# A change to a kernel

A Trainium2 kernel in raw Bass. Each change is traced through the code before it is run; then its result is given, and at the end why.

## The kernel

This version passes the check below. Parts that the changes do not touch are left out, as marked.

~~~python
from contextlib import ExitStack
import numpy as np
import concourse.bass as bass
from concourse import mybir
F32 = mybir.dt.float32
BF16 = mybir.dt.bfloat16
I32 = mybir.dt.int32
U32 = mybir.dt.uint32
ALU = mybir.AluOpType
ACT = mybir.ActivationFunctionType
AX = mybir.AxisListType.X
P = 128
B = 8
SEQ = 256
T = SEQ + 1
C = 256
HEADS = 16
D = C // HEADS
NS = 64
KC = C // P
TILES = 2 + B * SEQ // P
PARTS = 6
KS = PARTS * D
# ... lines 24 to 27 left out
SLOT_TILES = 24
SLOTS = SLOT_TILES * P
ROW = 2 * C + 1
NEG = -1.0e30
NO_ROW = 1 << 20
AB, AA = 64, 4
CH = 4
HC = 32
def constants():
# ... lines 37 to 51 left out
    valid = np.ones((P, TILES))
# ... lines 53 to 55 left out
    cols["prefer"] = np.tile(E - np.arange(E), (P, TILES))
    cols["full"] = np.tile(P * np.arange(TILES - 1), (P, E))
    cols["tile_no"] = np.tile(np.repeat(np.arange(SLOT_TILES), E), (P, 1))
    restart = np.ones((P, E, TILES))
# ... lines 60 to 62 left out
    for k, v in cols.items():
        at[k] = (off, v.shape[1])
        off += v.shape[1]
# ... lines 66 to 76 left out
    for k, v in halfs.items():
        atb[k] = (off, v.shape[1])
        off += v.shape[1]
    tableb = np.concatenate(list(halfs.values()), 1).astype(np.float32)
    out_row = np.full((P, TILES), NO_ROW)
    out_row[:B, 0] = np.arange(B) * T
    for b in range(B):
        for j in range(2):
            out_row[:, 2 + 2 * b + j] = b * T + 1 + j * P + p
    return table, at, tableb, atb, out_row.astype(np.int32)
def after(eng, semaphore, value):
    if not (isinstance(value, int) and value <= 0):
        eng.wait_ge(semaphore, value)
def col(x, n=1):
    return slice(x, x + n) if isinstance(x, int) else bass.ds(x, n)
def over(ap, axis, n):
    v = ap.unsqueeze(axis)
    shape = list(v.shape)
    shape[axis] = n
    return v.broadcast_to(shape)
class Layer:
    def __init__(self, name, causal):
        self.name, self.causal = name, causal
# ... lines 100 to 102 left out
def bass_vit_tower(nc, A, out, at, atb, n_table, n_tableb):
    ctx = ExitStack()
    with ctx:
        def sb(name, shape, dt=F32, where=None):
            return (where or ctx).enter_context(nc.sbuf_tensor(name, shape, dt))
        def sem(name):
            return ctx.enter_context(nc.semaphore(name))
# ... lines 110 to 114 left out
        x_seq = nc.dram_tensor("x_seq", [B, SEQ, C], F32, kind="Internal").ap()
        v_cls = [nc.dram_tensor(f"v_cls{n}", [B, C], F32, kind="Internal").ap() for n in range(2)]
        x_sorted = nc.dram_tensor("x_sorted", [SLOTS, ROW], F32, kind="Internal").ap()
        rows = sb("rows", [P, TILES, ROW])
        rows_i = rows[:, :, :].bitcast(I32)
        table = sb("table", [P, n_table])
        w1a = sb("w1a", [P, E, F])
        gate_in = sb("gate_in", [P, KC, E])
        lnv = sb("lnv", [P, 3 * C + E])
        stat3 = sb("stat3", [P, 2, 6])
        mv3 = sb("mv3", [P, 2, 2])
        ve3 = sb("ve3", [P, 2, 1])
        rstd3 = sb("rstd3", [P, 2, 1])
        half = sb("half", [P, 2])
        def tab(name, parts=P):
            o, n = at[name]
            return table[0:parts, o:o + n]
        ident = tab("ident")
        tok = ExitStack()
        zin = sb("zin", [P, 5, P], F32, tok)
        cin = sb("cin", [P, 2, B, P], F32, tok)
        zp = sb("zp", [P, 2, 8, P], F32, tok)
        zn = sb("zn", [P, 6, P], F32, tok)
        hre = [sb(f"hre{n}", [P, HC, AB], F32, tok) for n in range(2)]
        him = [sb(f"him{n}", [P, HC, AB], F32, tok) for n in range(2)]
        gre = [sb(f"gre{n}", [P, HC, AA, B], F32, tok) for n in range(2)]
# ... lines 141 to 147 stand in the diff
        pad = rows[:, 2, :]
        tok.close()
        att = ExitStack()
        tableb = sb("tableb", [P, n_tableb], BF16, att)
        def tabb(name, parts=P):
            o, n = atb[name]
            return tableb[0:parts, o:o + n]
        identb = tabb("identb")
        wqkv = sb("wqkv", [P, KC, 3 * C], F32, att)
        wout = sb("wout", [P, KC, C], F32, att)
        vecs = sb("vecs", [P, 3 * C + 2 * C], F32, att)
        QT = [sb(f"QT{n}", [KS, HEADS, T], BF16, att) for n in range(2)]
        KT = [sb(f"KT{n}", [KS, HEADS, T], BF16, att) for n in range(2)]
        QTc = sb("QTc", [KS, HEADS, B], BF16, att)
        KTc = sb("KTc", [KS, HEADS, B], BF16, att)
        QZ = sb("QZ", [KS, HEADS, 31], BF16, att)
        KZ = sb("KZ", [KS, HEADS, 31], BF16, att)
# ... lines 165 to 170 stand in the diff
        rstd = sb("rstd", [P, 2, 1], F32, att)
        stat2 = sb("stat2", [P, 2, 6], F32, att)
        mv2 = sb("mv2", [P, 2, 2], F32, att)
        ve2 = sb("ve2", [P, 2, 1], F32, att)
# ... lines 175 to 194 stand in the diff
        OTc = sb("OTc", [P, GROUPS, B], F32, att)
# ... lines 196 to 205 stand in the diff
        w2 = sb("w2", [P, E, FC, C], F32, moe)
        b1t = sb("b1t", [P, E, FC], F32, moe)
        b2r = sb("b2r", [P, E, C], F32, moe)
        GP = 3
        gn = [sb(f"gn{n}", [P, 2, C], F32, moe) for n in range(GP)]
        gT = [sb(f"gT{n}", [P, 4, P], F32, moe) for n in range(GP)]
        lg = sb("lg", [P, TILES, E], F32, moe)
        lmax = sb("lmax", [P, TILES], F32, moe)
        lc = sb("lc", [P, TILES, E], F32, moe)
        oh = sb("oh", [P, TILES, E], F32, moe)
        tot = sb("tot", [P, E, TILES], F32, moe)
        cum = sb("cum", [P, E, TILES], F32, moe)
        nt = sb("nt", [P, E], F32, moe)
        big = sb("big", [P, E * (TILES - 1)], F32, moe)
        ct = sb("ct", [P, E], F32, moe)
        base = sb("base", [P, E], F32, moe)
        slotf = sb("slotf", [P, TILES], F32, moe)
        slot = sb("slot", [P, TILES], U32, moe)
        exf = sb("exf", [P, SLOT_TILES, E], F32, moe)
        exr = sb("exr", [P, SLOT_TILES], F32, moe)
        ex = sb("ex", [P, SLOT_TILES], I32, moe)
        XB = 4
        xst = [rows[:, n, :] for n in range(XB)]
        yo = [rows[:, 4 + n // 2, (n % 2) * C:(n % 2 + 1) * C] for n in range(XB)]
        midT = [rows[:, 6 + 2 * n:8 + 2 * n, 0:512].rearrange(
            "p t (k q) -> p t k q", q=P) for n in range(2)]
        w1s = [rows[:, 10 + 4 * n:14 + 4 * n, 0:512] for n in range(2)]
        xT = [sb(f"xT{n}", [P, KC, P], F32, moe) for n in range(2)]
        in_tab = sem("in_tab"); in_z = sem("in_z"); in_cls = sem("in_cls")
        in_ln = sem("in_ln"); in_w1 = sem("in_w1"); in_w2 = sem("in_w2"); in_moe = sem("in_moe"); in_tabb = sem("in_tabb")
        filled = sem("filled"); pad_stored = sem("pad_stored")
# ... lines 237 to 243 stand in the diff
            L = Layer(name, causal)
            L.in_w = sem(name + "_in_w"); L.in_vec = sem(name + "_in_vec"); L.stat = sem(name + "_stat")
            L.mv = sem(name + "_mv"); L.rstd = sem(name + "_rstd"); L.hn = sem(name + "_hn")
            L.hnT_ps = sem(name + "_hnT_ps"); L.hnT = sem(name + "_hnT"); L.kq_ps = sem(name + "_kq_ps")
            L.qk = sem(name + "_qk"); L.v_ps = sem(name + "_v_ps"); L.v = sem(name + "_v"); L.va = sem(name + "_va")
            L.parts = sem(name + "_parts"); L.rest = sem(name + "_rest")
            L.kt_ps = sem(name + "_kt_ps"); L.qt_ps = sem(name + "_qt_ps"); L.kt = sem(name + "_kt")
            L.qt = sem(name + "_qt"); L.cls = sem(name + "_cls"); L.col0 = sem(name + "_col0")
            L.sq_ps = sem(name + "_sq_ps")
            L.mx = sem(name + "_mx"); L.ms = sem(name + "_ms"); L.scq_ps = sem(name + "_scq_ps")
            L.mc = sem(name + "_mc"); L.m3_ps = sem(name + "_m3_ps"); L.m3 = sem(name + "_m3")
            L.sck_ps = sem(name + "_sck_ps"); L.ec = sem(name + "_ec"); L.vb = sem(name + "_vb")
            L.st_ps = sem(name + "_st_ps"); L.exp = sem(name + "_exp"); L.pv = sem(name + "_pv")
            L.ot_raw = sem(name + "_ot_raw"); L.to_ps = sem(name + "_to_ps"); L.on = sem(name + "_on")
            L.onT_ps = sem(name + "_onT_ps"); L.onT = sem(name + "_onT"); L.otc = sem(name + "_otc")
            L.pj_ps = sem(name + "_pj_ps"); L.h = sem(name + "_h"); L.v_out = sem(name + "_v_out")
            L.vc = sem(name + "_vc")
            if causal:
                L.rc = sem(name + "_rc"); L.turn = sem(name + "_turn"); L.root = sem(name + "_root")
            else:
                L.ck_ps = sem(name + "_ck_ps"); L.ck = sem(name + "_ck")
                L.stat_a = sem(name + "_stat_a"); L.mv_a = sem(name + "_mv_a"); L.rstd_a = sem(name + "_rstd_a")
                L.x2 = sem(name + "_x2"); L.hb = sem(name + "_hb")
            layers.append(L)
        r_stat = sem("r_stat"); r_mv = sem("r_mv"); r_rstd = sem("r_rstd")
        r_res = sem("r_res"); r_hn = sem("r_hn"); r_hb = sem("r_hb"); r_gn = sem("r_gn")
        r_gT_ps = sem("r_gT_ps"); r_gT = sem("r_gT"); r_lg_ps = sem("r_lg_ps"); r_lg = sem("r_lg")
        r_step = sem("r_step"); r_cnt_ps = sem("r_cnt_ps"); r_slot = sem("r_slot")
        r_ex = sem("r_ex"); sorted_out = sem("sorted_out")
        m_x = [sem(f"m_x{n}") for n in range(XB)]
        m_xT_ps = sem("m_xT_ps"); m_xT = sem("m_xT"); m_w = sem("m_w")
        m_midT_ps = sem("m_midT_ps"); m_midT = sem("m_midT"); m_y_ps = sem("m_y_ps"); m_yb = sem("m_yb")
        m_yo = sem("m_yo")
        m_out = [sem(f"m_out{n}") for n in range(XB)]
# ... lines 278 to 283 stand in the diff
            sp.dma_start(zin[:, :, :], A["z_in"]).then_inc(in_z, 16)
            sp.dma_start(cin[:, :, :, :], A["c_in"]).then_inc(in_z, 16)
            sp.dma_start(table[:, :], A["table"]).then_inc(in_tab, 16)
            sp.wait_ge(filled, 3)
            for n in range(SLOT_TILES):
                sp.dma_start(x_sorted[n * P:(n + 1) * P, :], pad).then_inc(pad_stored, 16)
            sp.wait_ge(pad_stored, 16 * SLOT_TILES)
            sp.dma_start(rows_i[:, :, 2 * C:ROW], A["out_row"].unsqueeze(2), allow_slow_non_contiguous=True).then_inc(in_cls, 16)
            sp.dma_start(rows[0:B, 0, C:2 * C], A["cls"]).then_inc(in_cls, 16)
            sp.dma_start(lnv[:, :], A["lnv"]).then_inc(in_ln, 16)
# ... lines 294 to 311 stand in the diff
                    sp.wait_ge(layers[0].h, B + 1)
# ... lines 313 to 318 stand in the diff
                sp.dma_start(VC[:, :, :], v_cls[n].rearrange("b (h d) -> h b d", d=D)).then_inc(L.vc, 16)
            L = layers[1]
            sp.wait_ge(L.h, B + 1)
            sp.wait_ge(L.otc, B)
            sp.dma_start(b1t[:, :, :], A["b1t"]).then_inc(in_moe, 16)
            sp.dma_start(b2r[:, :, :], A["b2r"]).then_inc(in_moe, 16)
            for e in range(E):
                sp.dma_start(w1b[:, e, :], A["w1"][e, P:C, :]).then_inc(in_w1, 16)
            for e in range(E):
                sp.dma_start(w2[:, e, :, :], A["w2"][e].rearrange("(k p) f -> p k f", p=P)).then_inc(in_w2, 16)
            sp.wait_ge(sorted_out, 16 * (TILES - 1))
            for n in range(XB):
                sp.dma_start(xst[n], x_sorted[n * P:(n + 1) * P, :]).then_inc(m_x[n], 16)
            with sp.Fori(1, SLOT_TILES // XB) as m:
                for n in range(XB):
                    sp.wait_ge(m_out[n], 16 * m)
                    sp.dma_start(xst[n], x_sorted[bass.ds((XB * m + n) * P, P), :]).then_inc(m_x[n], 16)
        def bank(n):
            return {4: bank4, 5: bank5, 6: bank6, 7: bank7}[n]
        def tile_x(c, j):
            return rows[:, col(2 * c + j), C:2 * C].rearrange("p o f -> p (o f)")
        def tile_n(c, j):
            return rows[:, col(2 * c + j), 0:C].rearrange("p o f -> p (o f)")
# ... lines 342 to 347 left out
        def score_t_ps(L, h, i):
            if L.causal:
                return psT[:, h % 4, i * SEQ:i * SEQ + SEQ - i * P]
            return psT[:, 2 * (h % 2) + i, 0:T]
        def weights(L, h, i):
            if L.causal:
                return PT[h % NPT][:, :, :].rearrange("p i q -> p (i q)")[:, i * SEQ:i * SEQ + SEQ - i * P]
            return PT[h % NPT][:, i, 0:T]
        def expert_tiles(eng, one):
            for n in range(XB):
                one(eng, 0, n)
            with eng.Fori(1, SLOT_TILES // XB - 1) as m:
                for n in range(XB):
                    one(eng, m, n)
            for n in range(XB):
                one(eng, SLOT_TILES // XB - 1, n)
        def expert_of(eng, s):
            return eng.value_load(ex[0:1, col(s)], min_val=0, max_val=E - 1)
# ... lines 366 to 385 left out
        def pe_stacks(pe, L, c, steps=range(4)):
            for s in steps:
                j, h0 = s // 2, 8 * (s % 2)
                for q, (st, ps, out_sem, used) in enumerate(((KSt, bank5, L.kt_ps, L.kt), (QSt, bank6, L.qt_ps, L.qt))):
# ... lines 390 to 395 left out
                    for n in range(8):
                        mm = pe.transpose(pv[0:KS, n * P:(n + 1) * P],
                                          st[:, j, h0 + n, :, :].rearrange("p a d -> p (a d)"), identb)
                    mm.then_inc(out_sem, 1)
        def pe_scores(pe, L, c, buf, h):
# ... lines 401 to 404 left out
            for j in range(2):
                if h >= 2 and j == 0:
                    pe.wait_ge(L.mx, 32 * (c - 1) + 2 * (h - 1))
                keys = slice(0, 1 + (j + 1) * P) if L.causal else slice(1, T)
# ... lines 409 to 422 left out
        def pe_class_queries(pe, L, c, buf):
            pe.wait_ge(L.mx, 32 * c)
            n = 1 if L.causal else T
# ... lines 426 to 429 left out
        def pe_turn_maxima(pe, L, c):
            pe.wait_ge(L.ms, 4 * c)
            pv = bank6[:, :].bitcast(BF16)
            for j in range(2):
                mm = pe.transpose(pv[0:KS, j * P:(j + 1) * P], MS[:, j, :, :].rearrange("p a h -> p (a h)"), identb)
            mm.then_inc(L.m3_ps, 1)
        def pe_class_keys(pe, L, c, buf):
# ... lines 437 to 439 left out
            for h in range(HEADS):
                pe.matmul(bank7[0:HEADS, 0:T], KZ[:, h, HEADS - 1 - h:2 * HEADS - 1 - h], QT[buf][:, h, :],
                          start=(h == 0), stop=False)
            pe.matmul(bank7[0:HEADS, 0:T], tabb("selc", KS), M3[buf][:, :], start=False, stop=True).then_inc(L.sck_ps, 1)
        def pe_scores_t(pe, L, c, buf, h):
            n = HEADS * (c - 1) + h
            after(pe, L.exp, n - 3 if L.causal else n - 1)
            for i in range(2):
                ps = score_t_ps(L, h, i)
                q0 = q_from(L, i)
                pe.matmul(ps, KT[buf][:, h, 1 + i * P:1 + (i + 1) * P], QT[buf][:, h, q0:T],
# ... lines 451 to 454 left out
                mm = pe.matmul(ps, tabb("sel", KS)[:, h * P:(h + 1) * P], M3[buf][:, q0:T],
                               start=False, stop=True, skip_group_check=True)
            mm.then_inc(L.st_ps, 1)
        def pe_values(pe, L, c, buf, g):
# ... lines 459 to 463 left out
            pe.matmul(bank4[:, 0:T], VB[:, 4 * g:4 * g + 4, :].rearrange("p h d -> p (h d)"), EC[:, :],
                      start=True, stop=False, skip_group_check=True)
            pe.wait_ge(L.exp, HEADS * (c - 1) + 4 * g + 4)
            for i in range(2):
                q0 = q_from(L, i)
                for k in range(4):
                    h = 4 * g + k
                    mm = pe.matmul(bank4[32 * k:32 * k + 32, q0:T], VA[buf][:, i, h, :], weights(L, h, i),
# ... lines 472 to 503 left out
        def pe_round(pe, L, k, buf, value=True, score=True, front=True, back=True):
            if value:
                pe.wait_ge(L.v, min(k + 2, B + 1) if isinstance(k, int) else k + 2)
# ... lines 507 to 562 left out
        def rounds(eng, L, one):
            one(eng, L, 0, 0, value=False, back=False)
            one(eng, L, 1, 1, back=False)
            with eng.Fori(0, 2) as m:
                one(eng, L, 2 * m + 2, 0)
                one(eng, L, 2 * m + 3, 1)
            one(eng, L, 6, 0)
            one(eng, L, 7, 1, front=False)
            one(eng, L, 8, 0, front=False, score=False)
            one(eng, L, 9, 1, front=False, score=False, value=False)
# ... lines 573 to 592 left out
        def pe_routing(pe):
            pe.wait_ge(in_ln, 32)
            with pe.Fori(0, TILES // 2 // GP) as m:
# ... lines 596 to 612 left out
            pe.matmul(bank5[:, 0:TILES * E], tab("before"), flat, start=True, stop=True)
            pe.matmul(bank6[:, 0:TILES * E], tab("ones"), flat, start=True, stop=True).then_inc(r_cnt_ps, 1)
# ... lines 615 to 639 left out
        def pe_expert_tile(pe, m, n):
            s = XB * m + n
            if not (isinstance(s, int) and s == SLOT_TILES - 1):
                pe_sorted_turn(pe, m + (n + 1) // XB, (n + 1) % XB)
            pe_hidden(pe, s, n)
            if not (isinstance(s, int) and s == 0):
                pe_result(pe, s - 1, (n - 1) % XB)
        def pe_experts(pe):
# ... lines 648 to 653 left out
            pe_result(pe, SLOT_TILES - 1, XB - 1)
# ... lines 655 to 662 left out
                if j == 0:
                    after(act, L.turn, 14 * c)
                act.activation(qk[:, j, :], bank7[:, :], ACT.Copy).then_inc(L.qk, 1)
        def act_v(act, L, c):
            if L.causal:
                act.wait_ge(L.v_ps, c + 1)
                after(act, L.va, c)
                if isinstance(c, int) and c == 1:
                    act.wait_ge(L.v_out, 16)
                act.activation(vt[:, :, :].rearrange("p j f -> p (j f)"), bank7[:, :], ACT.Copy).then_inc(L.v, 1)
        def act_square(act, L, c):
            if L.causal:
                act.wait_ge(L.turn, 14 * c + 3)
                act.activation(yb[:, :, :], ya[:, :, :], ACT.Square).then_inc(L.root, 1)
        def act_root(act, L, c):
            if L.causal:
                act.wait_ge(L.turn, 14 * c + 5)
                act.activation(root0[:, :], msq[:, :], ACT.Ln).then_inc(L.root, 1)
                act.wait_ge(L.root, 3 * c + 2)
                act.activation(root0[:, :], root0[:, :], ACT.Exp, scale=-0.5).then_inc(L.root, 1)
        def act_high(act, L, c, kq):
            if kq == 0:
# ... lines 685 to 690 stand in the diff
            st = (KSt, QSt)[kq]
            act.wait_ge(L.rest, 8 * c + kq + 1)
            act.activation(st[:, :, :, 3 if kq == 0 else 1, :], heads_of(yb, kq), ACT.Copy).then_inc(L.parts, 1)
        def act_stacks(act, L, c, buf, steps=range(4)):
            for s in steps:
                j, h0 = s // 2, 8 * (s % 2)
                act.wait_ge(L.kt_ps, 4 * c + s + 1)
                if s == 0:
                    after(act, L.st_ps, HEADS * (c - 2))
                    if isinstance(c, int) and c == 2:
                        act.wait_ge(L.cls, 2)
                act.activation(KT[buf][:, h0:h0 + 8, 1 + j * P:1 + (j + 1) * P],
                               bank5[:, :].bitcast(BF16)[0:KS, :].rearrange("p (h q) -> p h q", q=P),
                               ACT.Copy).then_inc(L.kt, 1)
        def act_maxima(act, L, c, buf):
            act.wait_ge(L.m3_ps, c)
            after(act, L.st_ps, HEADS * (c - 2))
            act.activation(M3[buf][:, 1:T], bank6[:, :].bitcast(BF16)[0:KS, 0:SEQ], ACT.Copy).then_inc(L.m3, 1)
        def act_exp(act, L, c, h):
            n = HEADS * (c - 1) + h
            act.wait_ge(L.st_ps, n + 1)
# ... lines 712 to 715 left out
            else:
                e = act.activation(PT[h % NPT][:, :, :], psT[:, 2 * (h % 2):2 * (h % 2) + 2, 0:T], ACT.Exp)
            e.then_inc(L.exp, 1)
        def act_out(act, L, c, g):
# ... lines 720 to 722 left out
            act.activation(OT[:, g, :], bank4[:, 0:T], ACT.Copy).then_inc(L.ot_raw, 1)
# ... lines 724 to 739 left out
        def act_round(act, L, k, buf, value=True, score=True, front=True, back=True):
            if value:
                act.wait_ge(L.sck_ps, k)
                after(act, L.pv, GROUPS * (k - 1))
                act.activation(EC[0:HEADS, :], bank7[0:HEADS, 0:T], ACT.Exp).then_inc(L.ec, 1)
# ... lines 745 to 793 left out
        def tok_operands(q, kind, width, k):
# ... lines 795 to 797 left out
            if kind == "g0":
# ... lines 799 to 801 left out
                return x, y, o, lambda t: t[:, 0:B * HC].rearrange("p (c j g) -> p c j g", c=B, j=4)
            zz = lambda n: pick(zn[:, k, :] if n == 2 else zp[:, n, k, :])
            if kind in ("g1", "g2"):
                w = B if kind == "g1" else 2 * B
# ... lines 806 to 810 left out
            else:
                w = width
# ... lines 813 to 817 left out
            return x, y, o, lambda t: t[:, 0:HC * w].rearrange("p (j g b) -> p j g b", j=4, g=8)
# ... lines 819 to 851 left out
        def dve_v(dve, L, c):
            if not L.causal:
                dve.wait_ge(L.v_ps, c + 1)
                after(dve, L.va, c)
                if isinstance(c, int) and c == 1:
                    dve.wait_ge(L.v_out, 16)
                dve.tensor_tensor(vt[:, :, :], bank7[:, :].rearrange("p (j f) -> p j f", j=2),
                                  over(vecs[:, 2 * C:3 * C], 1, 2), ALU.add).then_inc(L.v, 1)
        def rope_table(name, c, d0, d1):
            first = 0 if isinstance(c, int) and c == 0 else 1
# ... lines 862 to 872 left out
        def dve_squares(dve, L, c):
            if L.causal:
# ... lines 875 to 877 left out
                dve.tensor_scalar(msq[:, :], ss[:, :], 1.0 / D, 1e-18, ALU.mult, ALU.max).then_inc(L.turn, 1)
        def dve_scale(dve, L, c):
            if L.causal:
                k = 14 * c
                dve.wait_ge(L.root, 3 * c + 3)
                dve.tensor_tensor(tmp[:, :], root0[:, :], root0[:, :], ALU.mult).then_inc(L.turn, 1)
                dve.wait_ge(L.turn, k + 6)
                dve.tensor_tensor(tmp[:, :], tmp[:, :], msq[:, :], ALU.mult).then_inc(L.turn, 1)
                dve.wait_ge(L.turn, k + 7)
                dve.tensor_scalar(tmp[:, :], tmp[:, :], -0.5, 1.5, ALU.mult, ALU.add).then_inc(L.turn, 1)
                dve.wait_ge(L.turn, k + 8)
                dve.tensor_tensor(tmp[:, :], tmp[:, :], root0[:, :], ALU.mult).then_inc(L.turn, 1)
                dve.wait_ge(L.turn, k + 9)
                dve.scalar_tensor_tensor(tmp[:, :], ss[:, :], 1.0 / D, tmp[:, :], ALU.mult, ALU.mult).then_inc(L.turn, 1)
                dve.wait_ge(L.turn, k + 10)
                dve.tensor_scalar(tmp[:, :], tmp[:, :], 1e-6, None, ALU.add).then_inc(L.turn, 1)
                dve.wait_ge(L.turn, k + 11)
                dve.reciprocal(ss[:, :], tmp[:, :]).then_inc(L.turn, 1)
# ... lines 896 to 917 left out
        def dve_stacks(dve, L, c, buf, steps=range(4)):
            for s in steps:
                j, h0 = s // 2, 8 * (s % 2)
                dve.wait_ge(L.qt_ps, 4 * c + s + 1)
                if s == 0:
                    after(dve, L.st_ps, HEADS * (c - 2))
                    if isinstance(c, int) and c == 2:
                        dve.wait_ge(L.cls, 2)
                dve.tensor_copy(QT[buf][:, h0:h0 + 8, 1 + j * P:1 + (j + 1) * P],
                                bank6[:, :].bitcast(BF16)[0:KS, :].rearrange("p (h q) -> p h q", q=P)).then_inc(L.qt, 1)
        def dve_max(dve, L, c, h):
            dve.wait_ge(L.sq_ps, 32 * (c - 1) + 2 * h + 2)
            if L.causal:
                for j in range(2):
                    dve.tensor_reduce(NM[:, j, h:h + 1], score_ps(L, h, j), AX, ALU.max, negate=True).then_inc(L.mx, 1)
            else:
                dve.tensor_reduce(NM[:, :, h:h + 1], bank(5 + h % 2)[:, :].rearrange("p (j q) -> p j q", j=2),
                                  AX, ALU.max, negate=True).then_inc(L.mx, 2)
        def dve_maxima(dve, L, c):
            dve.wait_ge(L.mx, 32 * c)
            after(dve, L.m3_ps, c - 1)
            if not L.causal:
                dve.wait_ge(L.ck_ps, c)
                dve.scalar_tensor_tensor(NM[:, :, :], bank7[:, 0:2 * HEADS].rearrange("p (j h) -> p j h", j=2), -1.0,
                                         NM[:, :, :], ALU.mult, ALU.min).then_inc(L.ck, 1)
                dve.wait_ge(L.ck, c)
            ms = [MS[:, :, k, 0:HEADS] for k in range(3)]
            dve.tensor_copy(ms[0], NM[:, :, :]).then_inc(L.ms, 1)
            dve.wait_ge(L.ms, 4 * (c - 1) + 1)
            dve.tensor_tensor(NR[:, :, :], NM[:, :, :], ms[0], ALU.subtract).then_inc(L.ms, 1)
            dve.wait_ge(L.ms, 4 * (c - 1) + 2)
            dve.tensor_copy(ms[1], NR[:, :, :]).then_inc(L.ms, 1)
            dve.wait_ge(L.ms, 4 * (c - 1) + 3)
            dve.tensor_tensor(ms[2], NR[:, :, :], ms[1], ALU.subtract).then_inc(L.ms, 1)
        def dve_class_maxima(dve, L, c, buf):
            n = 1 if L.causal else T
# ... lines 954 to 956 left out
            dve.tensor_reduce(NMC[:, :], bank5[0:HEADS, 0:n], AX, ALU.max, negate=True).then_inc(L.mc, 1)
            dve.wait_ge(L.mc, k + 1)
            dve.tensor_copy(M3[buf][0:HEADS, 0:1], NMC[:, :]).then_inc(L.mc, 1)
            dve.wait_ge(L.mc, k + 2)
            dve.tensor_tensor(NRC[:, :], NMC[:, :], M3[buf][0:HEADS, 0:1], ALU.subtract).then_inc(L.mc, 1)
            dve.wait_ge(L.mc, k + 3)
            dve.tensor_copy(MC[:, :], NRC[:, :]).then_inc(L.mc, 1)
            dve.wait_ge(L.mc, k + 4)
            dve.tensor_copy(M3[buf][32:32 + HEADS, 0:1], MC[:, :]).then_inc(L.mc, 1)
            dve.tensor_tensor(M3[buf][64:64 + HEADS, 0:1], NRC[:, :], MC[:, :], ALU.subtract).then_inc(L.mc, 1)
        def dve_out(dve, L, c, j, parts=P):
# ... lines 968 to 976 left out
        def dve_add(dve, L, c):
            o = C if L.causal else 0
            dve.wait_ge(L.pj_ps, c)
            t = rows[:, col(2 * c, 2), o:o + C]
            dve.tensor_tensor(t, t, bank7[:, :].rearrange("p (j f) -> p j f", j=2), ALU.add).then_inc(L.h, 1)
        def dve_second(dve, L, n):
            if not L.causal:
                c = 0 if isinstance(n, int) and n == B else n + 1
                dve.wait_ge(r_res, 2 * n + 1)
                dve_norm_stats(dve, n, lambda j: tile_n(c, j), stat3, mv3, r_stat, r_mv)
        def dve_second_out(dve, L, n):
            if not L.causal:
                c = 0 if isinstance(n, int) and n == B else n + 1
# ... lines 990 to 1007 left out
        def dve_round(dve, L, k, buf, value=True, score=True, front=True, back=True):
# ... lines 1009 to 1029 left out
                    dve_squares(dve, L, k + 2)
                if front and h == L.s_square + 3:
                    dve_scale(dve, L, k + 2)
                if back and h == L.s_out + 5:
                    dve_add(dve, L, k - 1)
                if back and h == 9:
                    dve_second(dve, L, k - 2)
                if back and h == 12:
                    dve_second_out(dve, L, k - 2)
                if score and h == 13:
                    dve_maxima(dve, L, k + 1)
                if score and h == 14:
                    dve_class_maxima(dve, L, k + 1, 1 - buf)
                if front and h in (L.s_high + 1, L.s_high + 2):
                    dve_rest(dve, L, k + 2, h - L.s_high - 1)
                if front and h == 15:
                    dve_low(dve, L, k + 2)
        def dve_attention(dve, L):
            dve.wait_ge(L.in_vec, 16)
            if not L.causal:
                dve.wait_ge(L.in_w, 32)
                dve.tensor_scalar(wqkv[:, :, C:2 * C], wqkv[:, :, C:2 * C], D ** -0.5, None, ALU.mult).then_inc(cleared, 1)
# ... lines 1052 to 1057 stand in the diff
            dve.wait_ge(L.pj_ps, B + 1)
            o = C if L.causal else 0
            dve.tensor_tensor(rows[0:B, 0, o:o + C], rows[0:B, 0, o:o + C], bank7[0:B, 0:C], ALU.add).then_inc(L.h, 1)
            dve.wait_ge(L.h, B + 1)
            dve_second(dve, L, B)
            dve_second_out(dve, L, B)
        def dve_routing(dve):
            with dve.Fori(0, TILES // 2 // GP) as m:
                for n in range(GP):
                    dve.wait_ge(r_lg_ps, GP * m + n + 1)
                    dve.tensor_tensor(lg[:, bass.ds(2 * (GP * m + n), 2), :], psT[:, n, 0:2 * E].rearrange("p (j e) -> p j e", e=E),
                                      over(lnv[:, 3 * C:3 * C + E], 1, 2), ALU.add).then_inc(r_lg, 1)
            n_r = [0]
            def step(ins):
                ins.then_inc(r_step, 1)
                n_r[0] += 1
                dve.wait_ge(r_step, n_r[0])
            dve.wait_ge(r_lg, TILES // 2)
            step(dve.tensor_reduce(lmax[:, :], lg[:, :, :], AX, ALU.max))
            step(dve.tensor_tensor(lc[:, :, :], lg[:, :, :], over(lmax[:, :], 2, E), ALU.is_equal))
            step(dve.tensor_tensor(lc[:, :, :], lc[:, :, :], tab("prefer").rearrange("p (t e) -> p t e", e=E), ALU.mult))
            step(dve.tensor_reduce(lmax[:, :], lc[:, :, :], AX, ALU.max))
# ... lines 1080 to 1083 left out
            step(dve.tensor_copy(tot[:, :, :], bank6[:, 0:TILES * E].rearrange("p (t e) -> p e t", e=E)))
# ... lines 1085 to 1087 left out
            step(dve.tensor_tensor(bigv, over(cum[:, :, TILES - 1], 2, TILES - 1),
# ... lines 1089 to 1094 left out
            step(dve.tensor_tensor(tot[:, :, :], tot[:, :, :], over(base[:, :], 2, TILES), ALU.add))
            step(dve.tensor_tensor(lc[:, :, :], bank5[:, 0:TILES * E].rearrange("p (t e) -> p t e", e=E),
# ... lines 1097 to 1100 left out
            step(dve.tensor_tensor(exf[:, :, :], over(ct[:, :], 1, SLOT_TILES),
# ... lines 1102 to 1112 left out
        def dve_expert_tile(dve, m, n):
# ... lines 1114 to 1121 left out
            if not (isinstance(s, int) and s == 0):
                dve_result(dve, s - 1, (n - 1) % XB)
        def dve_experts(dve):
            dve.wait_ge(in_moe, 32)
            expert_tiles(dve, dve_expert_tile)
            dve_result(dve, SLOT_TILES - 1, XB - 1)
# ... lines 1128 to 1157 left out
        def pool_values(pool, L, c, buf):
# ... lines 1159 to 1161 left out
            pool.tensor_copy(VA[buf][:, :, :, 0:D], by_head(vt)).then_inc(L.va, 1)
# ... lines 1163 to 1169 left out
        def pool_second(pool, L, n):
            if not L.causal:
                c = 0 if isinstance(n, int) and n == B else n + 1
                pool.wait_ge(L.h, n + 1)
                settle(pool)
                n2, x2 = rows[:, col(2 * c, 2), 0:C], rows[:, col(2 * c, 2), C:2 * C]
# ... lines 1176 to 1195 left out
        def pool_round(pool, L, k, buf, value=True, score=True, front=True, back=True):
# ... lines 1197 to 1232 left out
        def pool_scatter(pool):
            pool.wait_ge(r_slot, 1)
            pool.wait_ge(r_res, TILES)
            pool.wait_ge(in_cls, 32)
            pool.wait_ge(pad_stored, 16 * SLOT_TILES)
            for t in range(TILES):
                if t != 1:
                    n = B if t == 0 else P
                    pool.indirect_dma_start(out=x_sorted, out_offset=bass.IndirectOffsetOnAxis(ap=slot[0:n, t:t + 1], axis=0),
                                            in_=rows[0:n, t, :], in_offset=None).then_inc(sorted_out, 16)
            with pool.Fori(0, SLOT_TILES // XB) as m:
                for n in range(XB):
                    pool.wait_ge(m_yo, XB * m + n + 1)
                    settle(pool)
                    pool.indirect_dma_start(
                        out=out.rearrange("b t f -> (b t) f"),
                        out_offset=bass.IndirectOffsetOnAxis(ap=xst[n].bitcast(U32)[:, 2 * C:ROW], axis=0),
                        in_=yo[n], in_offset=None, bounds_check=B * T - 1, oob_is_err=False,
                    ).then_inc(m_out[n], 16)
            for n in range(XB):
                pool.wait_ge(m_out[n], 16 * (SLOT_TILES // XB))
        @block.tensor
        def _(pe):
            pe.wait_ge(in_tab, 16)
            for q in range(CH):
                pe.wait_ge(z_done, q + 1)
                pe.wait_ge(zi_done, q + 1)
                for n in range(2):
                    ps = bank5 if n == 0 else bank6
                    if q:
                        pe.wait_ge(x_sb, 2 * (q - 1) + n + 1)
                    v = ps[:, :].rearrange("p (g b) -> p g b", b=AB)
                    lo, hi = n * 64, n * 64 + 64
                    for g in range(8):
                        for part, (gg, hh) in enumerate(((gre, hre), (gim, him))):
                            for j in range(4):
                                r = 8 * j + g
                                mm = pe.matmul(v[32 * j:32 * j + 32, g, :],
                                               gg[q % 2][lo:hi, r, :, :].rearrange("p a c -> p (a c)"),
                                               hh[q % 2][lo:hi, r, :], start=(part == 0), stop=(part == 1),
                                               skip_group_check=True)
                    mm.then_inc(x_ps, 1)
            for L in layers:
                pe_attention(pe, L)
            pe_routing(pe)
            pe_experts(pe)
        @block.scalar
        def _(act):
            act.wait_ge(in_z, 32)
            act.activation(zt[:, 0:2, :], zin[:, 0:2, :], ACT.Exp).then_inc(exp_in, 1)
            for q in range(CH):
                for n in range(2):
# ... lines 1285 to 1290 stand in the diff
            with act.Fori(0, TILES // 2 // GP) as m:
                for n in range(GP):
                    act.activation(gn[n][:, :, :], rows[:, bass.ds(2 * (GP * m + n), 2), 0:C], ACT.Copy).then_inc(r_gn, 1)
                for n in range(GP):
                    act.wait_ge(r_gT_ps, GP * m + n + 1)
                    act.activation(gT[n][:, :, :].rearrange("p k q -> p (k q)"), bank(5 + n)[:, :], ACT.Copy).then_inc(r_gT, 1)
            act.wait_ge(r_ex, 1)
            act.wait_ge(in_w1, 32 * E)
            act.wait_ge(sorted_out, 16 * (TILES - 1))
            expert_tiles(act, act_expert_tile)
        @block.vector
        def _(dve):
            dve.memset(rows[:, 0:2, 0:2 * C], 0.0).then_inc(filled, 1)
            n_z = [0]
            def z(ins):
                ins.then_inc(z_step, 1)
                n_z[0] += 1
                dve.wait_ge(z_step, n_z[0])
            dve.wait_ge(exp_in, 1)
            dt, ea = zt[:, 0, :], zt[:, 1, :]
            ur, ui, den, num = (zt[:, k, :] for k in (2, 3, 4, 5))
            a, b = zt[:, 6, :], zt[:, 7, :]
# ... lines 1313 to 1317 left out
            z(dve.tensor_tensor(a, a, b, ALU.add))
            z(dve.tensor_scalar(num, a, -1.0, 1.0, ALU.mult, ALU.add))
            z(dve.tensor_scalar(den, ur, -1.0, 1.0, ALU.mult, ALU.add))
            z(dve.tensor_tensor(den, den, den, ALU.mult))
            z(dve.tensor_tensor(den, den, b, ALU.add))
            z(dve.reciprocal(den, den))
            z(dve.tensor_tensor(zr, num, den, ALU.mult))
            z(dve.scalar_tensor_tensor(zi, ui, 2.0, den, ALU.mult, ALU.mult))
            for k in range(8):
                zr, zi = zp[:, 0, k, :], zp[:, 1, k, :]
                if k:
                    pr, pi = zp[:, 0, k - 1, :], zp[:, 1, k - 1, :]
                    z(dve.tensor_tensor(a, pr, pr, ALU.mult))
                    z(dve.tensor_tensor(b, pi, pi, ALU.mult))
                    z(dve.tensor_tensor(zr, a, b, ALU.subtract))
                    z(dve.scalar_tensor_tensor(zi, pr, 2.0, pi, ALU.mult, ALU.mult))
                if k < 6:
                    z(dve.tensor_scalar(zn[:, k, :], zi, -1.0, None, ALU.mult))
            for n in range(2):
                dve.memset(hre[n][:, :, 0:1], 1.0).then_inc(h_one, 1)
            z(dve.tensor_scalar(zin[:, 3:5, :], zin[:, 3:5, :], 2.0, None, ALU.mult))
            n_d = 0
# ... lines 1340 to 1364 stand in the diff
            for n in range(2):
                dve.memset(M3[n][:, :], 0.0).then_inc(cleared, 1)
                dve.memset(VA[n][:, :, :, :], 0.0).then_inc(cleared, 1)
            dve.memset(VB[:, :, :], 0.0).then_inc(cleared, 1)
            dve.memset(QZ[:, :, :], 0.0).then_inc(cleared, 1)
            dve.memset(KZ[:, :, :], 0.0).then_inc(cleared, 1)
            dve.wait_ge(cleared, 9)
            for n in range(2):
# ... lines 1373 to 1379 stand in the diff
            dve_routing(dve)
            dve_experts(dve)
        @block.gpsimd
        def _(pool):
            pool.memset(pad[:, 0:2 * C], 0.0).then_inc(filled, 1)
            pool.memset(rows_i[:, 2, 2 * C:ROW], NO_ROW).then_inc(filled, 1)
            for n in range(2):
                pool.memset(him[n][:, :, 0:1], 0.0).then_inc(h_one, 1)
            pool.wait_ge(h_one, 4)
            n = 0
# ... lines 1390 to 1404 stand in the diff
            for L in layers:
                pool_attention(pool, L)
            pool_scatter(pool)
def kernel(**inputs):
    import concourse.bacc as _bacc
    import ml_dtypes
    from concourse.bass_utils import run_bass_kernel_spmd as _run
    a = {k: np.ascontiguousarray(v) for k, v in inputs.items()}
    def by_state(x):
        return x.reshape(2, P, NS).transpose(0, 2, 1).reshape(P, P)
    def rep(x):
        return np.broadcast_to(x.reshape(1, -1), (P, x.size))
    table, at, tableb, atb, out_row = constants()
    log_dt = np.broadcast_to(a["L0_tok_log_dt"][:, None], (2 * P, NS))
    b_ri, c_ri = a["L0_tok_B_ri"], a["x"]
    f = lambda k: a["L0_ffn_" + k]
    ker = dict(
        table=table, tableb=tableb.astype(ml_dtypes.bfloat16), out_row=out_row,
        z_in=np.stack([by_state(x) for x in (log_dt, a["L0_tok_inv_A_real"], a["L0_tok_A_imag"], b_ri[..., 0], b_ri[..., 1])], 1),
        c_in=np.stack([np.stack([by_state(c_ri[b, :, :, k]) for b in range(B)], 1) for k in range(2)], 1),
        cls=np.broadcast_to(a["cls_tok"].reshape(1, C), (B, C)),
        wqkv=np.stack([a["L0_attn_W_kqv"].T, np.concatenate([f("wk"), f("wq"), f("wv")], 1)]),
        wout=np.stack([a["L0_attn_W_proj"].T, f("wo")]),
# ... lines 1428 to 1438 left out
    for k, v in ker.items():
        arrays["in_" + k] = np.ascontiguousarray(v)
        args[k] = nc.dram_tensor("in_" + k, v.shape, mybir.dt.from_np(v.dtype), kind="ExternalInput").ap()
    out = nc.dram_tensor("out", (B, T, C), F32, kind="ExternalOutput").ap()
    bass_vit_tower(nc, args, out, at, atb, table.shape[1], tableb.shape[1])
    r = _run(nc, [arrays], core_ids=[0])
    return r.results[0]["out"]
~~~

## The check

Each version is built for the chip and then run in the instruction-level simulator with its race detector on. The run must end, and the outputs must be finite and agree with the reference within bounds. A version can fail by a data race, a semaphore race, a deadlock, NaN or inf, wrong values, a read of memory that it has not written, or a refusal by the build. The simulator fills memory that was never written with NaN and refuses most reads of bytes that still belong to an earlier tile.

## Change 1, to the kernel above

~~~diff
--- before.py
+++ after.py
@@ -141,7 +141,7 @@
         gim = [sb(f"gim{n}", [P, HC, AA, B], F32, tok) for n in range(2)]
         t1 = sb("t1", [P, HC * 32], F32, tok)
         t2 = sb("t2", [P, HC * 32], F32, tok)
-        t3 = sb("t3", [P, HC * 32], F32, tok)
+        t3 = [sb(f"t3{n}", [P, HC * 32], F32, tok) for n in range(2)]
         t4 = sb("t4", [P, HC * 32], F32, tok)
         xs_sb = sb("xs_sb", [P, 2, CH, 8, AB], F32, tok)
         zt = t1[:, :].rearrange("p (k r) -> p k r", k=8)
@@ -165,6 +165,14 @@
         VA = [sb(f"VA{n}", [P, 2, HEADS, 32], F32, att) for n in range(2)]
         VC = sb("VC", [HEADS, B, D], F32, att)
         VB = sb("VB", [P, HEADS, 32], F32, att)
+        NM = sb("NM", [P, 2, HEADS], F32, att)
+        NR = sb("NR", [P, 2, HEADS], F32, att)
+        MS = sb("MS", [P, 2, 3, 32], BF16, att)
+        NMC = sb("NMC", [HEADS, 1], F32, att)
+        NRC = sb("NRC", [HEADS, 1], F32, att)
+        MC = sb("MC", [HEADS, 1], BF16, att)
+        M3 = [sb(f"M3{n}", [KS, T], BF16, att) for n in range(2)]
+        EC = sb("EC", [P, T], F32, att)
         stat = sb("stat", [P, 2, 6], F32, att)
         mv = sb("mv", [P, 2, 2], F32, att)
         ve = sb("ve", [P, 2, 1], F32, att)
@@ -175,20 +183,16 @@
         rstd2 = sb("rstd2", [P, 2, 1], F32, att)
         hn = sb("hn", [P, 2, C], F32, att)
         hnT = sb("hnT", [P, 4, P], F32, att)
+        vt = sb("vt", [P, 2, C], F32, att)
         qk = sb("qk", [P, 2, 2 * C], F32, att)
         ya = sb("ya", [P, 2, 2 * C], F32, att)
         yb = sb("yb", [P, 2, 2 * C], F32, att)
         ss = sb("ss", [P, 64], F32, att)
+        msq = sb("msq", [P, 64], F32, att)
+        root0 = sb("root0", [P, 64], F32, att)
+        tmp = sb("tmp", [P, 64], F32, att)
         KSt = sb("KSt", [P, 2, HEADS, PARTS, D], BF16, att)
         QSt = sb("QSt", [P, 2, HEADS, PARTS, D], BF16, att)
-        NM = sb("NM", [P, 2, HEADS], F32, att)
-        NR = sb("NR", [P, 2, HEADS], F32, att)
-        MS = sb("MS", [P, 2, 3, 32], BF16, att)
-        NMC = sb("NMC", [HEADS, 1], F32, att)
-        NRC = sb("NRC", [HEADS, 1], F32, att)
-        MC = sb("MC", [HEADS, 1], BF16, att)
-        M3 = [sb(f"M3{n}", [KS, T], BF16, att) for n in range(2)]
-        EC = sb("EC", [P, T], F32, att)
         NPT = 8
         PT = [sb(f"PT{n}", [P, 2, T], F32, att) for n in range(NPT)]
         OT = sb("OT", [P, GROUPS, T], F32, att)
@@ -196,10 +200,6 @@
         RZ = sb("RZ", [P, HEADS], F32, att)
         ON = sb("ON", [P, 2, C], F32, att)
         ONT = sb("ONT", [P, 4, P], F32, att)
-        vt = sb("vt", [P, 2, C], F32, att)
-        msq = sb("msq", [P, 64], F32, att)
-        root0 = sb("root0", [P, 64], F32, att)
-        tmp = sb("tmp", [P, 64], F32, att)
         att.close()
         moe = ctx
         w1b = sb("w1b", [P, E, F], F32, moe)
@@ -237,7 +237,7 @@
         exp_in = sem("exp_in"); z_step = sem("z_step")
         h_one = sem("h_one")
         dve_step = sem("dve_step"); pool_step = sem("pool_step")
-        x_ps = sem("x_ps"); x_sb = sem("x_sb"); x_stored = sem("x_stored"); x_loaded = sem("x_loaded")
+        x_ps = sem("x_ps"); x_sb = sem("x_sb"); x_stored = [sem(f"x_stored{n}") for n in range(2)]; x_loaded = sem("x_loaded")
         cleared = sem("cleared"); z_done = sem("z_done"); zi_done = sem("zi_done")
         layers = []
         for name, causal in (("a", True), ("b", False)):
@@ -278,6 +278,19 @@
         passed = sem("passed")
         def settle(eng):
             eng.sem_inc(passed, 1)
+        def store_rows(eng, n):
+            eng.wait_ge(x_sb, 2 * CH - 1 + n)
+            for j in range(4):
+                for a in range(AA):
+                    lane = 32 * j + B * a
+                    eng.dma_start(
+                        x_seq[:, n * P + 32 * j:n * P + 32 * (j + 1), a * AB:(a + 1) * AB],
+                        xs_sb[lane:lane + B, n, :, :, :].rearrange("c q g b -> c (q g) b"),
+                    ).then_inc(x_stored[n], 16)
+        def load_rows(eng, n):
+            eng.wait_ge(x_stored[n], 16 * 4 * AA)
+            eng.dma_start(rows[:, 2:TILES, C:2 * C].rearrange("p (c j) f -> p c j f", j=2)[:, :, n, :],
+                          x_seq[:, n * P:(n + 1) * P, :].rearrange("c p f -> p c f")).then_inc(x_loaded, 16)
         block = ctx.enter_context(nc.Block())
         @block.sync
         def _(sp):
@@ -294,18 +307,8 @@
             sp.dma_start(gate_in[:, :, :], A["gate_w"].rearrange("(k p) e -> p k e", p=P)).then_inc(in_ln, 16)
             for e in range(E):
                 sp.dma_start(w1a[:, e, :], A["w1"][e, 0:P, :]).then_inc(in_w1, 16)
-            for n in range(2):
-                sp.wait_ge(x_sb, 2 * CH)
-                for j in range(4):
-                    for a in range(AA):
-                        lane = 32 * j + B * a
-                        sp.dma_start(
-                            x_seq[:, n * P + 32 * j:n * P + 32 * (j + 1), a * AB:(a + 1) * AB],
-                            xs_sb[lane:lane + B, n, :, :, :].rearrange("c q g b -> c (q g) b"),
-                        ).then_inc(x_stored, 16)
-            sp.wait_ge(x_stored, 16 * 2 * 4 * AA)
-            sp.dma_start(rows[:, 2:TILES, C:2 * C], x_seq.rearrange("c (j p) f -> p (c j) f", p=P)).then_inc(x_loaded, 16)
-            sp.wait_ge(pad_stored, 16 * SLOT_TILES)
+            sp.wait_ge(z_done, CH)
+            sp.wait_ge(zi_done, CH)
             sp.dma_start(tableb[:, :], A["tableb"]).then_inc(in_tabb, 16)
             for n, L in enumerate(layers):
                 if n:
@@ -313,6 +316,9 @@
                 sp.dma_start(wqkv[:, :, :], A["wqkv"][n].rearrange("(k p) f -> p k f", p=P)).then_inc(L.in_w, 16)
                 sp.dma_start(wout[:, :, :], A["wout"][n].rearrange("(k p) f -> p k f", p=P)).then_inc(L.in_w, 16)
                 sp.dma_start(vecs[:, :], A["vecs"][n]).then_inc(L.in_vec, 16)
+                if n == 0:
+                    store_rows(sp, 0)
+                    load_rows(sp, 0)
                 sp.wait_ge(L.v, 1)
                 sp.dma_start(v_cls[n].rearrange("b (h d) -> b h d", d=D), vt[0:B, 0, :].rearrange("p (h d) -> p h d", d=D)).then_inc(L.v_out, 16)
                 sp.wait_ge(L.v_out, 16)
@@ -685,6 +691,8 @@
                 act.wait_ge(L.turn if L.causal else L.qk, 14 * c + 14 if L.causal else 2 * c + 2)
                 after(act, L.kt_ps, 4 * c)
                 after(act, L.qt_ps, 4 * c)
+                if L.causal and isinstance(c, int) and c == 0:
+                    act.wait_ge(x_loaded, 32)
             st = (KSt, QSt)[kq]
             act.activation(st[:, :, :, 0, :], heads_of(ya if L.causal else qk, kq), ACT.Copy).then_inc(L.parts, 1)
         def act_mid(act, L, c, kq):
@@ -1052,6 +1060,8 @@
             dve.tensor_scalar(vecs[:, C:2 * C], vecs[:, C:2 * C], D ** -0.5, None, ALU.mult).then_inc(cleared, 1)
             dve.wait_ge(cleared, 13 if L.causal else 15)
             for c in range(2):
+                if c == 1 and L.causal:
+                    dve.wait_ge(x_loaded, 32)
                 dve_front(dve, L, c)
             rounds(dve, L, dve_round)
             dve_out(dve, L, B + 1, 0, parts=B)
@@ -1285,6 +1295,8 @@
                     act.wait_ge(x_ps, 2 * q + n + 1)
                     act.activation(xs_sb[:, n, q, :, :].rearrange("p g b -> p (g b)"),
                                    (bank5 if n == 0 else bank6)[:, :], ACT.Copy).then_inc(x_sb, 1)
+            store_rows(act, 1)
+            load_rows(act, 1)
             for L in layers:
                 act_attention(act, L)
             act.wait_ge(r_hb, TILES)
@@ -1340,25 +1352,26 @@
             for q in range(CH):
                 for kind, width, k in tok_steps():
                     n = n_d + 1
-                    if n > 1:
-                        dve.wait_ge(pool_step, 2 * (n - 1))
+                    if n > 2:
+                        dve.wait_ge(pool_step, 2 * (n - 2))
                     if kind == "g0" and q >= 2:
                         dve.wait_ge(x_ps, 2 * (q - 1))
                     (xr, xi), (yr, yi), (o_r, o_i), shape = tok_operands(q, kind, width, k)
-                    u1, u2, u3 = (shape(t) for t in (t1, t2, t3))
+                    u1, u2, u3 = (shape(t) for t in (t1, t2, t3[n % 2]))
                     dve.tensor_tensor(u3, xr, yi, ALU.mult).then_inc(dve_step, 1)
                     dve.tensor_tensor(u1, xr, yr, ALU.mult).then_inc(z_step, 1)
+                    if n > 1:
+                        dve.wait_ge(pool_step, 2 * (n - 1))
                     dve.tensor_tensor(u2, xi, yi, ALU.mult).then_inc(z_step, 1)
                     n_z[0] += 2
                     dve.wait_ge(z_step, n_z[0])
-                    if kind == "h" and width == 32 and True:
+                    if kind == "h" and width == 32:
                         dve.tensor_tensor(o_r, u1, u2, ALU.subtract).then_inc(z_done, 1)
                         dve.wait_ge(z_done, q + 1)
                     else:
                         z(dve.tensor_tensor(o_r, u1, u2, ALU.subtract))
                     n_d = n
-            dve.wait_ge(x_sb, 2 * CH)
-            dve.wait_ge(x_stored, 16 * 2 * 4 * AA)
+            dve.wait_ge(x_ps, 2 * CH)
             dve.wait_ge(pad_stored, 16 * SLOT_TILES)
             dve.memset(MS[:, :, :, :], 0.0).then_inc(cleared, 1)
             dve.memset(EC[:, :], 0.0).then_inc(cleared, 1)
@@ -1373,7 +1386,6 @@
                 dve.memset(VA[n][:, :, :, D:D + 1], 1.0).then_inc(cleared, 1)
             dve.tensor_copy(VB[0:HEADS, :, D:D + 1], tab("ident")[0:HEADS, 0:HEADS].unsqueeze(2)).then_inc(cleared, 1)
             dve.wait_ge(cleared, 12)
-            dve.wait_ge(x_loaded, 16)
             dve.wait_ge(in_cls, 32)
             for L in layers:
                 dve_attention(dve, L)
@@ -1390,15 +1402,17 @@
             for q in range(CH):
                 for kind, width, k in tok_steps():
                     n += 1
-                    pool.wait_ge(dve_step, n)
                     (xr, xi), (yr, yi), (o_r, o_i), shape = tok_operands(q, kind, width, k)
-                    u3, u4 = shape(t3), shape(t4)
+                    u3, u4 = shape(t3[n % 2]), shape(t4)
                     if n > 1:
                         pool.wait_ge(pool_step, 2 * (n - 1))
+                    else:
+                        pool.wait_ge(dve_step, 1)
                     if kind == "g0" and q >= 2:
                         pool.wait_ge(x_ps, 2 * (q - 1))
                     pool.tensor_tensor(u4, xi, yr, ALU.mult).then_inc(pool_step, 1)
                     pool.wait_ge(pool_step, 2 * n - 1)
+                    pool.wait_ge(dve_step, n)
                     pool.tensor_tensor(o_i, u3, u4, ALU.add).then_inc(pool_step, 1)
                 pool.wait_ge(pool_step, 2 * n)
                 pool.sem_inc(zi_done, 1)
~~~

### Trace

1. Inventory, in diff order.
- `t3` becomes two 4096-byte buffers.
- In `att`, `NM..EC`, `vt`, `msq`, `root0`, `tmp` move ahead of `KSt`/`QSt`. `x_stored` becomes two semaphores.
- New `store_rows`/`load_rows` handle half n of `xs_sb`, `x_seq` and `rows`.
- SP: the x_sb, x_stored and second pad_stored waits go. `z_done`/`zi_done` waits come before `tableb`. Half 0 moves after the weight loads.
- ACT: `x_loaded` 32 in `act_high` at c=0; half 1 before attention.
- DVE: `x_loaded` 32 before front c=1.
- Token loop: u3 waits for step n-2, u2 for step n-1.
- DVE tail: `x_ps` 8 replaces x_sb 8 and the x_stored wait; the x_loaded 16 wait goes.
- Pool: u4 issues before `dve_step` n.

2. Token loop, `t3`. At n=1 and n=2 DVE fills t3[1] and t3[0], both unused. At n=3 it refills t3[1] after `pool_step` 2, which is pool's add of step 1. At n=10 it waits 16, the add of step 8, the last reader of t3[0]. Pool reads u3 only after `dve_step` n. The reuse is ordered.

3. Does u3 = xr*yi at step n read what pool wrote at step n-1? The operand lines 795-817 are partly left out. The printed `zz` gives `zp`/`zn` slices, and returns are `x, y, o`. `zp` has powers 0 to 7; h needs six (`zn` has six) and g two more. That fits x = state and y = power of z. Then yi comes from DVE before n=1, and after g0 xr is DVE's own, waited through `z`. The read of pool's xi is u2, which follows `pool_step` 2(n-1). Similarly, after g0, u4 = xi*yr reads pool's own xi, waited, plus a z power made visible by the `dve_step` 1 wait. With the roles reversed both would race, but the placement of the waits matches this reading.

4. Can pool overrun DVE? Its add at n needs `dve_step` n, and DVE issues that u3 only after o_r of n-1 was waited. Running ahead touches only t4, whose last reader is covered by `pool_step` 2(n-1). Buffers of q>=2 still wait on `x_ps` at g0.

5. Token byte map, relative to the common start: zin 0, cin 2560, zp 10752, zn 18944, hre 22016, him 38400, gre 54784, gim 62976, t1 71168, t2 75264, t3 79360, t4 87552, xs_sb 91648 to 108032. Growth is 4096 bytes, and `att` reaches further (QSt plus 16448 bytes of PT), so the space peak does not rise.

6. `att` map with X = bytes of tableb: wqkv X, wout X+6144, vecs X+8192 to X+13312, QT to X+29760, KT to X+46208, KZ end X+48704, VA to X+56896, VB to X+59456, EC end about X+62200, hnT end about X+66450, yb end about X+80800, tmp end about X+81800, then KSt, QSt, PT. X is not printed; ident 128 plus sel 2048 plus selc make at least about 4.3 KB, and a mask would bring it near 5 KB.

7. SP now writes tableb, wqkv, wout, vecs after `z_done` 4 and `zi_done` 4. The range ends near 18.5 KB, over zin, cin, zp. Only DVE and pool read those once the exponentials are done; both counters come after their last products. PE may still read hre from 22016, which stays clear while X is at most 8704.

8. DVE memsets after `x_ps` 8: QZ up to EC, about X+62200, about 67 KB. Underneath lie him, gre, gim, read by PE. PE matmuls complete in order, so the eighth increment covers every read. xs_sb at 91648 is untouched, so dropping the x_stored wait costs nothing here.

9. Front c=0 runs while xs_sb is still being stored. Its hn, hnT, vt, qk, ya, yb, ss, msq, root0, tmp end at X+81800, about 87 KB, below 91648. What the reorder buys is that `MS`, `M3` and `EC`, which DVE memsets in step 8, now lie below `xs_sb`; in the old order they would lie in it. KSt ends past 91648 and QSt lies in xs_sb. Their first writer is `act_high` kq=0, with `x_loaded` 32 for int c=0; its kq=1 follows in ACT order, and `act_mid` needs `rest`. The subtracting engines need the high part first. PT and OT come later in the same chain.

10. Store: x_sb value 7 is ACT's copy q=3, n=0; value 8 is n=1. ACT is FIFO with x_sb as its only counter, so SP may store half 0 at 7 and ACT half 1 at 8. Each half has 4*4 DMAs of 16 = 256 on its own semaphore, equal to `16 * 4 * AA`. The full count implies the bytes landed.

11. Load: tiles 2+2c+n, shape [128, 8, 256] on both sides, the old mapping. The x_seq halves are disjoint. Pad is tile 2, written by half 0; SP passed `pad_stored` 384 before its earlier rows_i DMA. Half 1 writes only odd tiles. Columns 512 up are untouched. Both loads add to 32, and only 32 is awaited, so no mixed partial count can satisfy it.

12. Readers: DVE front c=0 uses tiles 0 and 1, covered by in_cls and the memset. Front c=1 reads tiles 2 and 3 after `x_loaded` 32. Engines taking its statistics follow transitively.

13. Hang check. `act_high` waits on SP's half 0, which needs x_sb 7, the z counters and pad_stored. SP does its load before `L.v` 1, so no cycle with `act_v`. DVE's c=1 wait needs only SP and ACT's prologue. Semaphores number about 154 of the 256 on the core, of which some are reserved.

14. PSUM: may PE write bank5 or bank6 while ACT evacuates q=3? `pe_stacks` follows `parts`, issued by ACT after its x_sb 8 wait. kq and v use bank7. The bank for hnT is in left-out lines; bank 5 or 6 there, without an ACT step before hn, would race. Nothing printed shows it.

15. MoE overlay: w1b 32768, w2 65536, b1t, b2r end near 106.8 KB. gn, gT, lg now cover VB to vt, buffers consumed before the last projection; their writers run after attention.

16. Weighing: no certain fault appears. The riskiest access is KSt/QSt over xs_sb, closed by `act.wait_ge(x_loaded, 32)`. Next are the early u3 and u4 products, resting on unseen operand lines. The forecast is a pass.

Verdict before the run: it passes the check (chance of passing: 82 in 100).

### Result

The version passed the check.

## Why change 1 passed

A near version failed with a data race:

~~~text
RaceCondition: Single-core race (core 0)
WRITE(QSt) without proper synchronization with prior op READ(xs_sb) that updates x_stored0 to 16, but this WRITE only waited on x_stored0 >= 0. The prior op is SDMA packets on HWDGE queue of SP (qSPDynamicHW) engines 0,1,2,3,4,5,6,7 (#43 on engine 0).
Prior Instruction I-100 :  SP DMACopy wait:S[x_sb]>=7 out=[dt.float32@x_seq_set:[[65536, 8], [256, 32], [1, 64]]] in=[dt.float32@xs_sb_set:[[4096, 8], [64, 32], [1, 64]]] queue=qSPDynamicHW mode=Copy oob_is_err=True cce_op=AluOpType.bypass single_packet=False ant_dge_precooked=True  update:S[x_stored0]+=16
[cut]
~~~

From that version to this one:

~~~diff
--- before.py
+++ after.py
@@ -144,5 +144,4 @@
         t3 = [sb(f"t3{n}", [P, HC * 32], F32, tok) for n in range(2)]
         t4 = sb("t4", [P, HC * 32], F32, tok)
-        sb("gap", [P, 512], F32, tok)
         xs_sb = sb("xs_sb", [P, 2, CH, 8, AB], F32, tok)
         zt = t1[:, :].rearrange("p (k r) -> p k r", k=8)
@@ -693,4 +692,6 @@
                 after(act, L.kt_ps, 4 * c)
                 after(act, L.qt_ps, 4 * c)
+                if L.causal and isinstance(c, int) and c == 0:
+                    act.wait_ge(x_loaded, 32)
             st = (KSt, QSt)[kq]
             act.activation(st[:, :, :, 0, :], heads_of(ya if L.causal else qk, kq), ACT.Copy).then_inc(L.parts, 1)
~~~

The place where this could most easily break is ACT's first write to `KSt`/`QSt`. Both follow `tmp`, which ends at about X+81778 when the sizes are summed without alignment padding (X is the unprinted byte size of `tableb`), so `QSt` spans about X+87922 to X+94066. `xs_sb` starts at 91648 and is still being read by the store DMAs. In the near version, `sb("gap", [P, 512], F32, tok)` moved `xs_sb` to 93696, which `QSt` still reaches, and `act_high` had no wait.

The message names that pair: WRITE(QSt) against READ(xs_sb) by SP's DMACopy with `S[x_sb]>=7`, which is `store_rows(sp, 0)`; the write "only waited on x_stored0 >= 0".

This version adds `act.wait_ge(x_loaded, 32)` at c = 0. The value 32 needs both loads, and each load follows `eng.wait_ge(x_stored[n], 16 * 4 * AA)`, i.e. 256, so all 32 stores have landed. Removing the gap does not part the buffers: it widens the overlap, so the wait decides.

The deciding rule, from the DMA skill page, is that only the full completion count shows a DMA is done. The message applies the same rule to the overwrite. DVE's own wait on `x_loaded`, before front c = 1, does not gate ACT at c = 0.

On a chip. No chip run of this version is shown, and a pass in the simulator leaves that open.

The trace in hindsight. The forecast was right. Step 9 decided it: it put `QSt` over `xs_sb` and closed the overlap with `x_loaded` 32; steps 10 and 11 recount to 16 stores of 16 = 256 and two loads = 32. Step 15 is false: "gn, gT, lg now cover VB to vt". With b2r ending near 106.8 KB and X near 5 KB, `gn` starts in `PT`, and `lg` ends near 119.6 KB, far past `vt` at about X+66418. Its sizes also rest on E and F, which are left out. Step 3 guessed unseen operand lines and step 14 left the hnT bank open; the pass settles both for the simulator only. Step 6's X is an estimate, and step 9's order through `rest` relies partly on left-out lines.

To carry over. When a change drops a wait for DMA reads of a buffer and lays later buffers over it, find by bytes the first writer on each engine that reaches it, and check that this writer waits for the full completion count, itself or through an engine that did.
